# A change to a kernel

A Trainium2 kernel in raw Bass. Each change is traced through the code before it is run; then its result is given, and at the end why.

## The inputs

From the reference program:

~~~python
kernel_name = 'mk_gnn_ffn_d2_gnn_r16_ba2c1b'
~~~

The reference program's inputs, by name, type and shape:

~~~text
x: float32 [3125, 512]
src: int32 [50000]
dst: int32 [50000]
L0_gnn_Ws: float32 [8, 512, 64]
L0_gnn_Wb: float32 [8, 64]
L0_gnn_a_w: float32 [8, 128]
L0_gnn_a_b: float32 [8]
L0_ffn_Wr: float32 [512, 8]
L0_ffn_W1: float32 [8, 512, 128]
L0_ffn_b1: float32 [8, 128]
L0_ffn_W2: float32 [8, 128, 512]
L0_ffn_b2: float32 [8, 512]
L1_gnn_W_l: float32 [512, 512]
L1_gnn_W_r: float32 [512, 512]
L1_gnn_b: float32 [512]
L1_ffn_gate_w: float32 [64, 512]
L1_ffn_w1: float32 [64, 512, 256]
L1_ffn_w3: float32 [64, 512, 256]
L1_ffn_w2: float32 [64, 256, 512]
L1_ffn_sw1: float32 [512, 512]
L1_ffn_sw3: float32 [512, 512]
L1_ffn_sw2: float32 [512, 512]
~~~

## The kernel

This version passes the check below. Parts that the changes do not touch are left out, as marked.

~~~python
from contextlib import ExitStack
import numpy as np
import concourse.bass as bass
from concourse import mybir
ALU = mybir.AluOpType
ACT = mybir.ActivationFunctionType
AX = mybir.AxisListType
F32 = mybir.dt.float32
BF16 = mybir.dt.bfloat16
I32 = mybir.dt.int32
U32 = mybir.dt.uint32
ds = bass.ds
P = 128
N = 3125
D = 512
KT = D // P
NT = -(-N // P)
NP = NT * P
# ... lines 19 to 33 left out
EXW = H0 + 1
EPS = 1e-5
E0, F0, CAP0 = 8, 128, 256
E1, F1, TOP, CAP1 = 64, 256, 2, 1024
ROUTE_SCALE = 2.5
NOV = (N * TOP) // P
NI1 = E1 + NOV
assert NI1 <= P and NET % EC == 0 and ER <= P and NET * P >= E
def pairs(eng, count, body):
    for u in range(2):
        body(u, 0, u)
    with eng.Fori(1, count // 2) as k:
        for u in range(2):
# ... lines 47 to 52 stand in the diff
def last(n):
    return isinstance(n, int) and n == NT - 1
class Chain:
    def __init__(self, eng, sem, base=0):
        self.eng, self.sem, self.base, self.n = eng, sem, base, 0
    def __call__(self, ins):
        self.n += 1
        ins.then_inc(self.sem, 1)
        self.eng.wait_ge(self.sem, self.base + self.n)
class Phase:
    def __init__(self, nc, name):
# ... lines 64 to 69 left out
    def sb(self, name, shape, dt=F32):
        return self.ctx.enter_context(self.nc.sbuf_tensor(f"{self.name}_{name}", shape, dt))
    def ps(self, name, shape, dt=F32):
        return self.ctx.enter_context(self.nc.psum_tensor(f"{self.name}_{name}", shape, dt))
    def sem(self, name):
        s = self.ctx.enter_context(self.nc.semaphore(f"{self.name}_{name}"))
        self.sems.append(s.num)
        return s
    def gather_sem(self, name):
        return self.nc.alloc_semaphore(f"{self.name}_{name}")
# ... lines 80 to 83 left out
                def _(g):
                    for n in sorted(counted):
                        if n - 1 not in counted:
                            end = n
                            while end in counted:
                                end += 1
                            g.sem_clear(range(n, end))
# ... lines 91 to 96 left out
class Norm:
    def __init__(self, p, nc):
        self.nc = nc
        self.st = p.sb("ln_st", [P, 6])
        self.mv = p.sb("ln_mv", [P, 2])
        self.sd = p.sb("ln_sd", [P, 2])
        self.junk = p.sb("ln_junk", [P, 1])
# ... lines 104 to 106 left out
    def vector(self, v, n, x, out, done):
        ch, vv = Chain(v, self.chain, n * 3), self.nc.vector
# ... lines 109 to 111 left out
        vv.tensor_scalar(self.sd[:, 0:1], self.mv[:, 1:2], EPS, None, ALU.add).then_inc(self.var, 1)
        v.wait_ge(self.root, n + 1)
        ch(vv.reciprocal(self.sd[:, 1:2], self.sd[:, 1:2]))
        vv.tensor_scalar(out, x, self.mv[:, 0:1], self.sd[:, 1:2], ALU.subtract, ALU.mult).then_inc(done, 1)
# ... lines 116 to 118 left out
def build(nc, a, out, stop):
    dram = lambda name, shape, dt=F32: nc.dram_tensor(name, shape, dt, kind="Internal").ap()
# ... lines 121 to 124 left out
    xmid = dram("xmid", [NP, D])
    tab1 = dram("tab1", [NP, D + E0])
    sid = dram("sid", [E0, CAP0], I32)
    tab2 = dram("tab2", [NP, D])
    tab3 = dram("tab3", [NP, D])
    xsh = dram("xsh", [NP, D])
    ys = dram("ys", [NI1 * P, D])
    with ExitStack() as top:
        sb = lambda name, shape, dt=F32: top.enter_context(nc.sbuf_tensor(name, shape, dt))
        K = Shared()
        K.ident = sb("ident", [P, P])
        K.iota = sb("iota", [P, P])
        K.ones = sb("ones", [P, P])
        K.part = sb("part", [P, 1])
        K.src = sb("src_of_item", [P, NIT * SUP], I32)
        K.rel = sb("rel_of_item", [P, NIT * SUP])
        K.blk = sb("blk_of_item", [1, NIT], I32)
        K.junk = sb("junk", [P, D])
        K.xsup = sb("xsup", [1, NX], I32)
        phase_project(nc, K, a, tab0, tabs, esrc, edst)
        phase_tables(nc, K, esrc, edst)
        with nc.sbuf_tensor("acc", [P, NT, D + EXW], F32) as acc:
            with nc.sbuf_tensor("ex", [P, NIT * SUP, EXW], F32) as ex:
                phase_scores(nc, K, tab0, tabs, edst, ex)
                phase_aggregate(nc, K, "g0", tab0, ROW, ex, acc)
            with nc.sbuf_tensor("logits0", [P, NT, E0], F32) as lg:
                phase_attend(nc, K, a, acc, xmid, tab1, lg)
                phase_route0(nc, K, lg, tab1, sid)
        phase_experts0(nc, K, a, tab1, sid, xmid)
        if stop == 2:
            return phase_copy(nc, K, xmid, out)
        phase_norm2(nc, K, xmid, tab2)
        K.mv = sb("ln_mv3", [P, NT, 2])
        with nc.sbuf_tensor("acc1", [P, NT, D + 1], F32) as acc:
            phase_aggregate(nc, K, "g1", tab2, D, None, acc)
            phase_sage(nc, K, a, acc, tab2, xmid, K.mv)
        if stop == 3:
            return phase_copy(nc, K, xmid, out)
        K.slot = sb("slot_of_item", [P, NI1], I32)
        K.ovf = sb("ovf", [1, P], I32)
        K.nov = sb("nov", [1, 1], I32)
        K.pair = sb("pair_slot", [P, NT, TOP], I32)
        K.gate = sb("pair_gate", [P, NT, TOP])
        with nc.sbuf_tensor("scores1", [P, NT, E1], F32) as sc:
            phase_shared(nc, K, a, xmid, tab3, xsh, sc)
            phase_route1(nc, K, sc)
        phase_experts1(nc, K, a, tab3, ys)
        phase_combine(nc, K, xsh, ys, out)
def phase_project(nc, K, a, tab0, tabs, esrc, edst):
    with Phase(nc, "pj") as p:
        w = p.sb("w", [P, KT, D + 2 * H0])
        aw = p.sb("aw", [P, H0, 2 * HD])
        prod = p.sb("prod", [P, D])
# ... lines 178 to 181 left out
        xt = p.sb("xt", [P, 2, D])
        xn = p.sb("xn", [P, 2, D])
# ... lines 184 to 187 left out
        psT = [p.ps(f"psT{u}", [P, D]) for u in range(2)]
# ... lines 189 to 192 left out
        wl = p.sem("wl")
# ... lines 194 to 196 left out
        xl = [p.sem(f"xl{u}") for u in range(2)]
        normed = p.sem("normed")
        turned = p.sem("turned")
# ... lines 200 to 203 left out
        vch = p.sem("vch")
# ... lines 205 to 207 left out
        def _(g):
            nc.gpsimd.memset(K.ident[:], 0.0).then_inc(idz, 1)
# ... lines 210 to 220 left out
        def _(s):
# ... lines 222 to 228 left out
            def load(n, k, u):
                wait(s, normed, n - 1)
                rows = TAIL if last(n) else P
                src = a["x"][n * P:N, :] if last(n) else a["x"][ds(n * P, P), :]
                s.dma_start(xt[0:rows, u, :], src).then_inc(xl[u], 16)
            pairs(s, NT, load)
        @b.scalar
        def _(c):
# ... lines 237 to 249 left out
            def step(n, k, u):
                if not last(n):
                    ln.scalar(c, n + 1)
                c.wait_ge(turned, n + 1)
                nc.scalar.activation(xnT[:, u, :], psT[u][:], ACT.Copy).then_inc(turned_sb, 1)
                if not (isinstance(n, int) and n == 0):
                    store(n - 1, k + u - 1, 1 - u)
# ... lines 257 to 282 left out
        def _(v):
# ... lines 284 to 307 left out
            def step(n, k, u):
                if not last(n):
                    norm(n + 1, k + u, 1 - u)
                evacuate(n, k, u)
            norm(0, 0, 0)
            pairs(v, NT, step)
def phase_tables(nc, K, esrc, edst):
    with Phase(nc, "tb") as p:
# ... lines 316 to 333 left out
        psX = p.ps("psX", [P, D])
        psY = p.ps("psY", [P, D])
# ... lines 336 to 339 left out
        turned = p.sem("turned")
        gat = p.gather_sem("gat")
        xin = p.sem("xin")
        vch = p.sem("vch")
# ... lines 344 to 349 left out
        def _(s):
            s.dma_start(rowi[:, 0], tiles(flat(esrc))).then_inc(ld, 16)
            s.dma_start(rowi[:, 1], tiles(flat(edst)[SUP * P:SUP * P + ESLOT])).then_inc(ld, 16)
            with nc.allow_non_contiguous_dma(reason="one word per super tile"):
                s.dma_start(b0i[:], edst[1:1 + NSUP, 0:1].rearrange("s o -> o s")).then_inc(ld, 16)
        @b.gpsimd
        def _(g):
            nc.gpsimd.iota(xlow[:], [[0, 1]], base=P, channel_multiplier=P,
                           allow_small_or_imprecise_dtypes=True).then_inc(lowr, 1)
            g.wait_ge(xin, 1)
            g.indirect_dma_start(xi[:, 0, :], None, esrc, bass.IndirectOffsetOnAxis(xsti[:, 2:3], 0)).then_inc(gat, 16)
            g.indirect_dma_start(xi[:, 1, :], None, edst, bass.IndirectOffsetOnAxis(xsti[:, 3:4], 0)).then_inc(gat, 16)
            g.wait_ge(gat, 32)
# ... lines 363 to 425 left out
def phase_scores(nc, K, tab0, tabs, edst, ex):
    NI = NIT * SUP
    with Phase(nc, "sc") as p:
# ... lines 429 to 447 left out
        psT = [p.ps(f"psT{u}", [P, D]) for u in range(2)]
# ... lines 449 to 457 left out
        def _(s):
            s.dma_start(tT[:], tab0[:, D + H0:ROW].rearrange("(t p) h -> p t h", p=P)).then_inc(ld, 16)
            for j in range(3):
                s.dma_start(di[:, j], tiles(flat(edst)[SUP * P - 1 + j:SUP * P - 1 + j + ESLOT])).then_inc(ld, 16)
        @b.gpsimd
        def _(g):
            for j in range(NET):
                g.indirect_dma_start(S[:, j, :], None, tabs,
                                     bass.IndirectOffsetOnAxis(K.src[:, j:j + 1], 0)).then_inc(got, 16)
            g.wait_ge(got, 16 * NET)
# ... lines 468 to 553 left out
            def step(n, k, u):
                if not isinstance(n, int) or n < NIT - 1:
                    onehot(n + 1, k, 1 - u)
                tcopy(n, k, u)
# ... lines 558 to 609 left out
GQ = 4
def phase_aggregate(nc, K, name, table, row, ex, acc):
    with Phase(nc, name) as p:
# ... lines 613 to 617 left out
        got = [p.gather_sem(f"got{q}") for q in range(GQ)]
# ... lines 619 to 658 left out
        def _(v):
# ... lines 660 to 683 left out
            def step(n, k, q):
                if not isinstance(n, int) or n < NIT - 1:
                    prep(n + 1, k + (q + 1) // GQ, (q + 1) % GQ)
                add(n, k, q)
# ... lines 688 to 695 left out
        def _(s):
            s.dma_start(out, src[0:N]).then_inc(d, 16)
            s.wait_ge(d, 16)
# ... lines 699 to 702 left out
def phase_attend(nc, K, a, acc, xmid, tab1, lg):
    with Phase(nc, "at") as p:
        wr = p.sb("wr", [P, KT, E0])
        xt = p.sb("xt", [P, 2, D])
        x1 = p.sb("x1", [P, 2, D])
        den = p.sb("den", [P, NT, H0])
        xn = p.sb("xn", [P, 2, D])
        xnT = p.sb("xnT", [P, 2, D])
        psT = [p.ps(f"psT{u}", [P, D]) for u in range(2)]
        psL = [p.ps(f"psL{u}", [P, D]) for u in range(2)]
        ln = Norm(p, nc)
        wl = p.sem("wl"); normed = p.sem("normed"); turned = p.sem("turned"); copied = p.sem("copied")
        prod = p.sem("prod"); read = p.sem("read"); vch = p.sem("vch"); dch = p.sem("dch")
        xl = [p.sem(f"xl{u}") for u in range(2)]
        st = [p.sem(f"st{u}") for u in range(2)]
        b = p.block(K.counted)
        @b.sync
        def _(s):
            s.dma_start(wr[:], a["L0_ffn_Wr"].rearrange("(kt p) e -> p kt e", p=P)).then_inc(wl, 16)
            def load(n, k, u):
                wait(s, normed, n - 1)
                s.dma_start(xt[0:rows_of(n), u, :], tile_rows(a["x"], n)).then_inc(xl[u], 16)
            pairs(s, NT, load)
        @b.scalar
        def _(c):
            def step(n, k, u):
                ln.scalar(c, n)
                c.wait_ge(normed, n + 1)
                c.dma_start(xmid[ds(n * P, P), :], x1[:, u, :]).then_inc(st[u], 16)
                c.dma_start(tab1[ds(n * P, P), 0:D], xn[:, u, :]).then_inc(st[u], 16)
                c.wait_ge(turned, n + 1)
                nc.scalar.activation(xnT[:, u, :], psT[u][:], ACT.Copy).then_inc(copied, 1)
# ... lines 735 to 753 left out
        def _(v):
# ... lines 755 to 769 left out
            def step(n, k, u):
                if not last(n):
                    norm(n + 1, k + u, 1 - u)
                v.wait_ge(prod, n + 1)
                vv.tensor_scalar(lg[:, ds(n, 1), :].rearrange("p o e -> p (o e)"), psL[u][:, 0:E0], 0.0, None,
                                 ALU.add).then_inc(read, 1)
# ... lines 776 to 778 left out
def phase_route0(nc, K, lg, tab1, sid):
# ... lines 780 to 782 left out
    with Phase(nc, "r0") as p:
# ... lines 784 to 809 left out
        ps = [p.ps(f"ps{u}", [P, D]) for u in range(4)]
# ... lines 811 to 815 left out
        def _(g):
            nc.gpsimd.affine_select(out=tri[:], in_=K.ones[:], compare_op=ALU.is_gt, fill=0.0, base=0,
                                    pattern=[[1, P]], channel_multiplier=-1).then_inc(g1, 1)
            nc.gpsimd.iota(tio[:], [[1, NT]], base=0, channel_multiplier=0,
                           allow_small_or_imprecise_dtypes=True).then_inc(g1, 1)
        @b.sync
        def _(s):
            s.wait_ge(dd, 1)
            s.dma_start(tab1[:, D:D + E0].rearrange("(t p) e -> p t e", p=P), v_[:]).then_inc(st, 16)
            s.wait_ge(dd, 2)
            s.dma_start(sid.rearrange("e (a b) -> a e b", b=S), idi[:]).then_inc(st, 16)
            s.wait_ge(st, 32)
        @b.scalar
        def _(c):
            c.wait_ge(ex, 1)
            nc.scalar.activation(v_[:], v_[:], ACT.Exp).then_inc(xe, 1)
        flat = lambda t: t[:].rearrange("p t e -> p (t e)")
        @b.tensor
        def _(t):
# ... lines 835 to 841 left out
            def count(n, k, u):
# ... lines 843 to 861 left out
        def _(v):
# ... lines 863 to 889 left out
            def step(n, k, u):
# ... lines 891 to 937 left out
def phase_experts0(nc, K, a, tab1, sid, xmid):
# ... lines 939 to 941 left out
    with Phase(nc, "e0") as p:
# ... lines 943 to 945 left out
        w2 = p.sb("w2", [F0, E0, D])
        b1 = p.sb("b1", [F0, E0])
        b2 = p.sb("b2", [P, E0, D])
        xT = p.sb("xT", [P, 2, KT, CAP0])
        hT = p.sb("hT", [F0, 2, CAP0])
        y = p.sb("y", [P, 2, HC, D])
        psT = [p.ps(f"psT{u}", [P, D]) for u in range(4)]
        psH = [p.ps(f"psH{u}", [P, D]) for u in range(2)]
        psY = [p.ps(f"psY{u}", [P, D]) for u in range(2)]
        il = p.sem("il"); wl = p.sem("wl"); got = p.gather_sem("got"); turned = p.sem("turned"); cop = p.sem("cop")
        hd = p.sem("hd"); act = p.sem("act"); yd = p.sem("yd"); yb = p.sem("yb"); yr = p.sem("yr"); sca = p.gather_sem("sca")
# ... lines 957 to 984 left out
        def _(t):
# ... lines 986 to 988 left out
            for e in range(E0):
# ... lines 990 to 1003 left out
                for c in range(HC):
                    wait(t, yb, HC * e + c - 1)
                    tens.matmul(psY[c][:], hT[:, u, c * P:(c + 1) * P], w2[:, e, :],
                                start=True, stop=True).then_inc(yd, 1)
        @b.scalar
        def _(c_):
            for e in range(E0):
                u = e % 2
                for c in range(HC):
                    c_.wait_ge(turned, HC * e + c + 1)
                    wait(c_, hd, e - 1)
                    nc.scalar.activation(xT[:, u, :, c * P:(c + 1) * P],
                                         psT[2 * u + c][:].rearrange("p (k t) -> p k t", k=KT), ACT.Copy).then_inc(cop, 1)
                c_.wait_ge(hd, e + 1)
                wait(c_, yd, HC * (e - 1))
                nc.scalar.activation(hT[:, u, :], psH[u][:, 0:CAP0], ACT.Gelu, bias=b1[:, e:e + 1]).then_inc(act, 1)
# ... lines 1020 to 1025 left out
        def _(v):
            for e in range(E0):
                for c in range(HC):
                    v.wait_ge(yd, HC * e + c + 1)
                    wait(v, sca, 16 * HC * (e - 1))
                    nc.vector.tensor_tensor(y[:, e % 2, c, :], psY[c][:], b2[:, e, :], ALU.add).then_inc(yb, 1)
def phase_norm2(nc, K, xmid, tab2):
    with Phase(nc, "n2") as p:
        xt = p.sb("xt", [P, 2, D])
        xn = p.sb("xn", [P, 2, D])
        ln = Norm(p, nc)
        normed = p.sem("normed")
        xl = [p.sem(f"xl{u}") for u in range(2)]
        st = [p.sem(f"st{u}") for u in range(2)]
        b = p.block(K.counted)
        @b.sync
        def _(s):
            def load(n, k, u):
                wait(s, normed, n - 1)
                s.dma_start(xt[:, u, :], xmid[ds(n * P, P), :]).then_inc(xl[u], 16)
            pairs(s, NT, load)
        @b.scalar
        def _(c):
            def step(n, k, u):
                ln.scalar(c, n)
                c.wait_ge(normed, n + 1)
                c.dma_start(tab2[ds(n * P, P), :], xn[:, u, :]).then_inc(st[u], 16)
            pairs(c, NT, step)
            for u in range(2):
                c.wait_ge(st[u], 16 * ((NT + 1 - u) // 2))
        @b.vector
        def _(v):
            def step(n, k, u):
                v.wait_ge(xl[u], k * 16 + 16)
                wait(v, st[u], k * 16)
                ln.vector(v, n, xt[:, u, :], xn[:, u, :], normed)
            pairs(v, NT, step)
def phase_sage(nc, K, a, acc, tab2, xmid, mv):
    with Phase(nc, "sg") as p:
        w = p.sb("w", [P, 2 * KT, D])
        bb = p.sb("bb", [P, D])
        deg = p.sb("deg", [P, NT, 1])
        xt = p.sb("xt", [P, 2, D])
        xn = p.sb("xn", [P, 2, 2, D])
        xT = p.sb("xT", [P, 2, 2 * KT, P])
        h = p.sb("h", [P, 2, D])
        sg = p.sb("sg", [P, 2, D])
        x3 = p.sb("x3", [P, 2, D])
        bst = p.sb("bst", [P, 6])
        junk = p.sb("junk", [P, 1])
        bmv = p.sb("bmv", [P, 2])
        psT = [p.ps(f"psT{u}", [P, D]) for u in range(4)]
        psH = [p.ps(f"psH{u}", [P, D]) for u in range(2)]
        wl = p.sem("wl"); md = p.sem("md"); turned = p.sem("turned"); cop = p.sem("cop"); prod = p.sem("prod")
        hs = p.sem("hs"); sgd = p.sem("sgd"); xd = p.sem("xd"); vch = p.sem("vch"); dch = p.sem("dch"); fin = p.sem("fin")
        vf = p.sem("vf")
        xl = [p.sem(f"xl{u}") for u in range(2)]
        nl = [p.sem(f"nl{u}") for u in range(2)]
        st = [p.sem(f"st{u}") for u in range(2)]
        b = p.block(K.counted)
        @b.sync
        def _(s):
            s.dma_start(w[:, 0:KT], a["L1_gnn_W_l"].rearrange("(k p) d -> p k d", p=P)).then_inc(wl, 16)
            s.dma_start(w[:, KT:], a["L1_gnn_W_r"].rearrange("(k p) d -> p k d", p=P)).then_inc(wl, 16)
            s.dma_start(bb[:], a["L1_gnn_b"].partition_broadcast(P)).then_inc(wl, 16)
            def load(n, k, u):
                wait(s, turned, n - 1)
                s.dma_start(xn[:, u, 1, :], tab2[ds(n * P, P), :]).then_inc(nl[u], 16)
                wait(s, xd, n - 1)
                s.dma_start(xt[:, u, :], xmid[ds(n * P, P), :]).then_inc(xl[u], 16)
            pairs(s, NT, load)
# ... lines 1097 to 1113 stand in the diff
                c.wait_ge(st[u], 16 * ((NT + 1 - u) // 2))
# ... lines 1115 to 1134 stand in the diff
            d = Chain(v, dch)
# ... lines 1136 to 1163 stand in the diff
def phase_shared(nc, K, a, xmid, tab3, xsh, sc):
    with Phase(nc, "sh") as p:
        w13 = p.sb("w13", [P, 2, KT, D])
        w2 = p.sb("w2", [P, KT, D])
        gw = p.sb("gw", [E1, D])
        gT = p.sb("gT", [P, KT, E1])
        xt = p.sb("xt", [P, 3, D])
        xn = p.sb("xn", [P, 2, D])
        xT = p.sb("xT", [P, 2, KT, P])
        sg = p.sb("sg", [P, 2, D])
        hh = p.sb("hh", [P, 2, D])
        hT = p.sb("hT", [P, 2, KT, P])
        z = p.sb("z", [P, 2, D])
        psT = p.ps("psT", [P, D])
        psU = p.ps("psU", [P, D])
# ... lines 1179 to 1181 left out
        psY = p.ps("psY", [P, D])
        wl = p.sem("wl"); nd = p.sem("nd"); turned = p.sem("turned"); cop = p.sem("cop"); ab = p.sem("ab")
        sgd = p.sem("sgd"); hd = p.sem("hd"); ht = p.sem("ht"); hc = p.sem("hc"); yd = p.sem("yd"); zd = p.sem("zd")
        scd = p.sem("scd"); gt = p.sem("gt"); gc = p.sem("gc"); vch = p.sem("vch")
        xl = [p.sem(f"xl{u}") for u in range(2)]
# ... lines 1187 to 1190 left out
        def _(s):
            s.dma_start(gw[:], a["L1_ffn_gate_w"]).then_inc(wl, 16)
            for j, nm in enumerate(("L1_ffn_sw1", "L1_ffn_sw3")):
                s.dma_start(w13[:, j], a[nm].rearrange("(k p) d -> p k d", p=P)).then_inc(wl, 16)
            s.dma_start(w2[:], a["L1_ffn_sw2"].rearrange("(k p) d -> p k d", p=P)).then_inc(wl, 16)
            def load(n, k, u):
                wait(s, zd, n - 1)
                s.dma_start(xt[:, u, :], xmid[ds(n * P, P), :]).then_inc(xl[u], 16)
            pairs(s, NT, load)
        @b.scalar
        def _(c):
            c.wait_ge(gt, 1)
            nc.scalar.activation(gT[:], psG[:, 0:KT * E1].rearrange("p (k e) -> p k e", k=KT), ACT.Copy).then_inc(gc, 1)
            def step(n, k, u):
                c.wait_ge(nd, n + 1)
                c.dma_start(tab3[ds(n * P, P), :], xn[:, u, :]).then_inc(sn[u], 16)
                c.wait_ge(turned, n + 1)
                nc.scalar.activation(xT[:, u], psT[:].rearrange("p (k t) -> p k t", k=KT), ACT.Copy).then_inc(cop, 1)
                c.wait_ge(ab, n + 1)
                wait(c, hd, n - 1)
                nc.scalar.activation(sg[:, u, :], psA[u][:], ACT.Sigmoid)
                nc.scalar.activation(sc[:, ds(n, 1), :].rearrange("p o e -> p (o e)"), psG[:, 0:E1],
                                     ACT.Sigmoid).then_inc(sgd, 1)
                c.wait_ge(ht, n + 1)
                nc.scalar.activation(hT[:, u], psU[:].rearrange("p (k t) -> p k t", k=KT), ACT.Copy).then_inc(hc, 1)
# ... lines 1216 to 1218 left out
            c.wait_ge(sgd, NT)
# ... lines 1220 to 1223 left out
        def _(t):
# ... lines 1225 to 1230 left out
            def up(n, k, u):
# ... lines 1232 to 1253 left out
            def step(n, k, u):
                up(n, k, u)
                down(n, k, u)
            pairs(t, NT, step)
        @b.vector
        def _(v):
            vv = nc.vector
            def norm(n, k, u):
                v.wait_ge(xl[u], k * 16 + 16)
                wait(v, sn[u], k * 16)
                mean = K.mv[:, ds(n, 1), 0:1].rearrange("p o d -> p (o d)")
                rstd = K.mv[:, ds(n, 1), 1:2].rearrange("p o d -> p (o d)")
                vv.tensor_scalar(xn[:, u, :], xt[:, u, :], mean, rstd, ALU.subtract, ALU.mult).then_inc(nd, 1)
            def step(n, k, u):
# ... lines 1268 to 1279 left out
def phase_route1(nc, K, sc):
# ... lines 1281 to 1283 left out
    with Phase(nc, "r1") as p:
# ... lines 1285 to 1291 left out
        within = p.sb("within", [P, NT, E1])
# ... lines 1293 to 1298 left out
        ovi = p.sb("ovi", [P, E1])
        ovx = p.sb("ovx", [P, E1])
# ... lines 1301 to 1306 left out
        item = p.sb("item", [P, NT, TOP])
# ... lines 1308 to 1316 left out
        ps = [p.ps(f"ps{u}", [P, D]) for u in range(4)]
        psI = p.ps("psI", [P, D])
        psT = p.ps("psT", [P, D])
# ... lines 1320 to 1323 left out
        def _(g):
            nc.gpsimd.affine_select(out=tri[:], in_=K.ones[:], compare_op=ALU.is_gt, fill=0.0, base=0,
                                    pattern=[[1, P]], channel_multiplier=-1).then_inc(g1, 1)
            nc.gpsimd.iota(tio[:], [[1, NT], [0, TOP]], base=0, channel_multiplier=0,
                           allow_small_or_imprecise_dtypes=True).then_inc(g1, 1)
        @b.tensor
        def _(t):
# ... lines 1331 to 1353 left out
            tens.transpose(psT[:, 0:NI1], idf[:], K.ident[0:NI1, 0:NI1]).then_inc(vt, 1)
        @b.vector
        def _(v):
# ... lines 1357 to 1381 left out
            for c in range(CH):
                v.wait_ge(vt, 1 + c)
                vv.tensor_copy(within[:, c * TC:(c + 1) * TC, :].rearrange("p t e -> p (t e)"), ps[0][:, 0:TC * E1])
                vv.tensor_copy(tot[:, :, c * TC:(c + 1) * TC],
                               ps[1][:, 0:TC * E1].rearrange("p (t e) -> p e t", e=E1)).then_inc(tv, 1)
            v.wait_ge(tv, CH + 1)
            fl = lambda t: t[:].rearrange("p e t -> p (e t)")
            ch(vv.tensor_tensor_scan(fl(inc), fl(keep), fl(tot), 0.0, ALU.mult, ALU.add))
            ch(vv.tensor_scalar(n_e[:], inc[:, :, NT - 1], float(CAP1), None, ALU.min))
            ch(vv.tensor_tensor(inc[:], inc[:], tot[:], ALU.subtract))
            ch(vv.tensor_tensor(within[:], within[:], inc[:].rearrange("p e t -> p t e"), ALU.add))
            ch(vv.tensor_scalar(n_e[:], n_e[:], -1.0, None, ALU.add))
            ch(vv.tensor_copy(ni[:, 0], n_e[:]))
            ch(vv.tensor_single_scalar(ni[:, 1], ni[:, 0], 7, ALU.arith_shift_right))
# ... lines 1396 to 1403 stand in the diff
            v.wait_ge(vt, CH + 1)
            ch(vv.tensor_copy(K.ovf[:], ps[2][0:1, 0:P]))
            for k in range(TOP):
                ch(vv.tensor_tensor(both[:], oh[:, k], within[:], ALU.mult))
                ch(vv.tensor_reduce(pos[:, :, k], both[:], AX.X, ALU.add))
                ch(vv.tensor_tensor(both[:], oh[:, k], ovx[:].unsqueeze(1).to_broadcast([P, NT, E1]), ALU.mult))
                ch(vv.tensor_reduce(ovb[:, :, k], both[:], AX.X, ALU.add))
            ch(vv.tensor_copy(qi[:, 0], pos[:]))
            ch(vv.tensor_single_scalar(qi[:, 1], qi[:, 0], 7, ALU.arith_shift_right))
            ch(vv.tensor_single_scalar(qi[:, 2], qi[:, 0], P - 1, ALU.bitwise_and))
# ... lines 1414 to 1416 left out
            ch(vv.tensor_scalar(tmp[:], tmp[:], float(E1 - 1), None, ALU.add))
            ch(vv.tensor_tensor(tmp[:], tmp[:], exf[:], ALU.subtract))
            ch(vv.tensor_tensor(tmp[:], tmp[:], far[:], ALU.mult))
            ch(vv.tensor_tensor(item[:], tmp[:], exf[:], ALU.add))
            ch(vv.tensor_scalar(valid[:], pos[:], float(CAP1), None, ALU.is_lt))
            ch(vv.tensor_scalar(tmp[:], item[:], float(P), None, ALU.mult))
            ch(vv.tensor_tensor(tmp[:], tmp[:], qf[:, 1], ALU.add))
            ch(vv.tensor_tensor(tmp[:], tmp[:], valid[:], ALU.mult))
            ch(vv.tensor_scalar(tmp[:], tmp[:], float(NI1 * P - 1), None, ALU.min))
# ... lines 1426 to 1429 left out
            ch(vv.tensor_tensor(item[:], item[:], valid[:], ALU.add))
            fi = item[:].rearrange("p t k -> p (t k)")
            lo = qf[:, 1].rearrange("p t k -> p (t k)")
            ti = tio[:].rearrange("p t k -> p (t k)")
            def pairo(n, k, u):
                wait(v, om, n - 1)
                vv.tensor_scalar(oa[:, u, :], K.iota[:, 0:NI1], fi[:, ds(n, 1)], None, ALU.is_equal)
                vv.tensor_scalar(ob[:, u, 0, :], K.iota[:], lo[:, ds(n, 1)], K.part[:], ALU.is_equal, ALU.mult)
                vv.tensor_scalar(ob[:, u, 1, :], K.iota[:], lo[:, ds(n, 1)], ti[:, ds(n, 1)], ALU.is_equal,
                                 ALU.mult).then_inc(od, 1)
            pairs(v, NT * TOP, pairo)
            v.wait_ge(om, NT * TOP)
            ch(vv.tensor_scalar(idf[:], psI[0:NI1, P:2 * P], float(P), None, ALU.mult))
            vv.tensor_tensor(idf[:], idf[:], psI[0:NI1, 0:P], ALU.add).then_inc(oc, 1)
# ... lines 1444 to 1553 stand in the diff
        g = p.sb("g", [P, 2, TOP, D])
        o = p.sb("o", [P, 2, D])
        zl = [p.sem(f"zl{u}") for u in range(2)]
        got = [p.gather_sem(f"got{u}") for u in range(2)]
        st = [p.sem(f"st{u}") for u in range(2)]
        half = p.sem("half"); od = p.sem("od")
        b = p.block(K.counted)
        @b.sync
        def _(s):
            def load(n, k, u):
                wait(s, od, n - 1)
                s.dma_start(z[:, u, :], xsh[ds(n * P, P), :]).then_inc(zl[u], 16)
            pairs(s, NT, load)
        @b.gpsimd
        def _(q):
            for n in range(NT):
                wait(q, od, n - 1)
                for k in range(TOP):
                    q.indirect_dma_start(g[:, n % 2, k, :], None, ys,
                                         bass.IndirectOffsetOnAxis(K.pair[:, n, k:k + 1], 0)).then_inc(got[n % 2], 16)
        @b.scalar
        def _(c):
            def store(n, k, u):
                c.wait_ge(od, n + 1)
                c.dma_start(tile_rows(out, n), o[0:rows_of(n), u, :]).then_inc(st[u], 16)
            pairs(c, NT, store)
            for u in range(2):
                c.wait_ge(st[u], 16 * ((NT + 1 - u) // 2))
        @b.vector
        def _(v):
            def step(n, k, u):
                v.wait_ge(zl[u], k * 16 + 16)
                v.wait_ge(got[u], k * 32 + 32)
                wait(v, st[u], k * 16)
# ... lines 1588 to 1603 left out
    return run(nc, [arrays], core_ids=[0]).results[0]["out_x"]
~~~

## The check

Each version is built for the chip and then run in the instruction-level simulator with its race detector on. The run must end, and the outputs must be finite and agree with the reference within bounds. A version can fail by a data race, a semaphore race, a deadlock, NaN or inf, wrong values, a read of memory that it has not written, or a refusal by the build. The simulator fills memory that was never written with NaN and refuses most reads of bytes that still belong to an earlier tile.

## Change 1, to the kernel above

~~~diff
--- before.py
+++ after.py
@@ -47,6 +47,24 @@
             body(k * 2 + u, k, u)
     if count % 2:
         body(count - 1, count // 2, 0)
+def skewed(eng, count, skew, body, unroll=2, total=None):
+    first = -(-(skew + 2) // unroll)
+    for n in range(first * unroll):
+        body(n, n // unroll, n % unroll)
+    turns = count // unroll if total is None else total
+    with eng.Fori(first, turns) as k:
+        for u in range(unroll):
+            body(k * unroll + u, k, u)
+    if total is None:
+        for n in range(turns * unroll, count + skew):
+            body(n, n // unroll, n % unroll)
+    else:
+        for u in range(skew):
+            body(total * unroll + u, total, u)
+def back(n, k, u, j):
+    return n - j, k + (u - j) // 2, (u - j) % 2
+def within(n, count):
+    return not isinstance(n, int) or 0 <= n < count
 def wait(eng, sem, value):
     if not isinstance(value, int) or value > 0:
         eng.wait_ge(sem, value)
@@ -1097,17 +1115,23 @@
         @b.scalar
         def _(c):
             def step(n, k, u):
-                c.wait_ge(turned, n + 1)
-                for j in range(2):
-                    ins = nc.scalar.activation(xT[:, u, j * KT:(j + 1) * KT, :],
-                                               psT[2 * u + j][:].rearrange("p (k t) -> p k t", k=KT), ACT.Copy)
-                ins.then_inc(cop, 1)
-                c.wait_ge(hs, n + 1)
-                wait(c, xd, n - 1)
-                nc.scalar.activation(sg[:, u, :], h[:, u, :], ACT.Sigmoid).then_inc(sgd, 1)
-                c.wait_ge(xd, n + 1)
-                c.dma_start(xmid[ds(n * P, P), :], x3[:, u, :]).then_inc(st[u], 16)
-            pairs(c, NT, step)
+                if within(n, NT):
+                    c.wait_ge(turned, n + 1)
+                    wait(c, prod, n - 1)
+                    for j in range(2):
+                        ins = nc.scalar.activation(xT[:, u, j * KT:(j + 1) * KT, :],
+                                                   psT[2 * u + j][:].rearrange("p (k t) -> p k t", k=KT), ACT.Copy)
+                    ins.then_inc(cop, 1)
+                m, km, um = back(n, k, u, 1)
+                if within(m, NT):
+                    c.wait_ge(hs, m + 1)
+                    wait(c, xd, m - 1)
+                    nc.scalar.activation(sg[:, um, :], h[:, um, :], ACT.Sigmoid).then_inc(sgd, 1)
+                m, km, um = back(n, k, u, 2)
+                if within(m, NT):
+                    c.wait_ge(xd, m + 1)
+                    c.dma_start(xmid[ds(m * P, P), :], x3[:, um, :]).then_inc(st[um], 16)
+            skewed(c, NT, 2, step)
             c.wait_ge(vf, 1)
             nc.scalar.activation(mv[:, :, 1:2], mv[:, :, 1:2], ACT.Sqrt).then_inc(fin, 1)
             for u in range(2):
@@ -1115,20 +1139,25 @@
         @b.tensor
         def _(t):
             t.wait_ge(wl, 48)
-            def tile(n, k, u):
-                t.wait_ge(md, n + 1)
-                t.wait_ge(nl[u], k * 16 + 16)
-                for j in range(2):
-                    for kt in range(KT):
-                        ins = nc.tensor.transpose(psT[2 * u + j][:, kt * P:(kt + 1) * P],
-                                                  xn[:, u, j, kt * P:(kt + 1) * P], K.ident[:])
-                ins.then_inc(turned, 1)
-                t.wait_ge(cop, n + 1)
-                wait(t, hs, n - 1)
-                for kt in range(2 * KT):
-                    ins = nc.tensor.matmul(psH[u][:], xT[:, u, kt, :], w[:, kt, :], start=(kt == 0), stop=(kt == 2 * KT - 1))
-                ins.then_inc(prod, 1)
-            pairs(t, NT, tile)
+            def step(n, k, u):
+                if within(n, NT):
+                    t.wait_ge(md, n + 1)
+                    t.wait_ge(nl[u], k * 16 + 16)
+                    wait(t, cop, n - 1)
+                    for j in range(2):
+                        for kt in range(KT):
+                            ins = nc.tensor.transpose(psT[2 * u + j][:, kt * P:(kt + 1) * P],
+                                                      xn[:, u, j, kt * P:(kt + 1) * P], K.ident[:])
+                    ins.then_inc(turned, 1)
+                m, km, um = back(n, k, u, 1)
+                if within(m, NT):
+                    t.wait_ge(cop, m + 1)
+                    wait(t, hs, m - 1)
+                    for kt in range(2 * KT):
+                        ins = nc.tensor.matmul(psH[um][:], xT[:, um, kt, :], w[:, kt, :],
+                                               start=(kt == 0), stop=(kt == 2 * KT - 1))
+                    ins.then_inc(prod, 1)
+            skewed(t, NT, 1, step)
         @b.vector
         def _(v):
             vv = nc.vector
@@ -1136,28 +1165,30 @@
             d(vv.tensor_scalar(deg[:], acc[:, :, D:D + 1], 1.0, None, ALU.max))
             d(vv.reciprocal(deg[:], deg[:]))
             v.wait_ge(wl, 48)
-            def mean(n, k, u):
-                wait(v, turned, n - 1)
-                vv.tensor_scalar(xn[:, u, 0, :], acc[:, ds(n, 1), 0:D].rearrange("p o d -> p (o d)"),
-                                 deg[:, ds(n, 1), :].rearrange("p o d -> p (o d)"), None, ALU.mult).then_inc(md, 1)
             def step(n, k, u):
-                if not last(n):
-                    mean(n + 1, k + u, 1 - u)
-                v.wait_ge(prod, n + 1)
-                vv.tensor_tensor(h[:, u, :], psH[u][:], bb[:], ALU.add).then_inc(hs, 1)
-                v.wait_ge(sgd, n + 1)
-                ch = Chain(v, vch, n * 4)
-                ch(vv.tensor_tensor(sg[:, u, :], sg[:, u, :], h[:, u, :], ALU.mult))
-                v.wait_ge(xl[u], k * 16 + 16)
-                wait(v, st[u], k * 16)
-                vv.tensor_tensor(x3[:, u, :], sg[:, u, :], xt[:, u, :], ALU.add).then_inc(xd, 1)
-                v.wait_ge(xd, n + 1)
-                ch(vv.bn_stats(bst[:], x3[:, u, :]))
-                vv.tensor_scalar(junk[:], bst[:, 0:1], 1.0, None, ALU.mult)
-                ch(vv.bn_aggr(bmv[:], bst[:]))
-                ch(vv.tensor_scalar(mv[:, ds(n, 1), :].rearrange("p o d -> p (o d)"), bmv[:], 0.0, None, ALU.add))
-            mean(0, 0, 0)
-            pairs(v, NT, step)
+                if within(n, NT):
+                    wait(v, turned, n - 1)
+                    vv.tensor_scalar(xn[:, u, 0, :], acc[:, ds(n, 1), 0:D].rearrange("p o d -> p (o d)"),
+                                     deg[:, ds(n, 1), :].rearrange("p o d -> p (o d)"), None, ALU.mult).then_inc(md, 1)
+                m, km, um = back(n, k, u, 2)
+                if within(m, NT):
+                    v.wait_ge(prod, m + 1)
+                    wait(v, sgd, m - 1)
+                    vv.tensor_tensor(h[:, um, :], psH[um][:], bb[:], ALU.add).then_inc(hs, 1)
+                m, km, um = back(n, k, u, 3)
+                if within(m, NT):
+                    v.wait_ge(sgd, m + 1)
+                    ch = Chain(v, vch, m * 4)
+                    ch(vv.tensor_tensor(sg[:, um, :], sg[:, um, :], h[:, um, :], ALU.mult))
+                    v.wait_ge(xl[um], km * 16 + 16)
+                    wait(v, st[um], km * 16)
+                    vv.tensor_tensor(x3[:, um, :], sg[:, um, :], xt[:, um, :], ALU.add).then_inc(xd, 1)
+                    v.wait_ge(xd, m + 1)
+                    ch(vv.bn_stats(bst[:], x3[:, um, :]))
+                    vv.tensor_scalar(junk[:], bst[:, 0:1], 1.0, None, ALU.mult)
+                    ch(vv.bn_aggr(bmv[:], bst[:]))
+                    ch(vv.tensor_scalar(mv[:, ds(m, 1), :].rearrange("p o d -> p (o d)"), bmv[:], 0.0, None, ALU.add))
+            skewed(v, NT, 3, step)
             vv.tensor_scalar(mv[:, :, 1:2], mv[:, :, 1:2], EPS, None, ALU.add).then_inc(vf, 1)
             v.wait_ge(fin, 1)
             d(vv.reciprocal(mv[:, :, 1:2], mv[:, :, 1:2]))
@@ -1396,8 +1427,10 @@
             ch(vv.tensor_copy(ovt[:], ni[:, 1]))
             ch(vv.tensor_scalar(ovt[:], ovt[:], 0.0, None, ALU.max))
             ch(vv.tensor_tensor_scan(ovi[:], ovt[:], zero[:], 0.0, ALU.add, ALU.add))
+            ch(vv.tensor_scalar(ovx[0:1, 0:1], ovi[0:1, E1 - 1:E1], float(E1 - 1), None, ALU.add))
+            ch(vv.tensor_copy(K.nov[:], ovx[0:1, 0:1]))
+            ch(vv.tensor_single_scalar(K.nov[:], K.nov[:], 2, ALU.arith_shift_right))
             ch(vv.tensor_tensor(ovx[:], ovi[:], ovt[:], ALU.subtract))
-            ch(vv.tensor_copy(K.nov[:], ovi[0:1, E1 - 1:E1]))
             ch(vv.tensor_scalar(zero[:], ovi[:], K.part[:], None, ALU.is_le))
             ch(vv.tensor_reduce(oq[:], zero[:], AX.X, ALU.add))
             vv.tensor_scalar(oq[:], oq[:], float(E1 - 1), None, ALU.min).then_inc(tv, 1)
@@ -1444,110 +1477,174 @@
             v.wait_ge(vt, CH + 2)
             ch(vv.tensor_copy(K.slot[:], psT[:, 0:NI1]))
 def phase_experts1(nc, K, a, tab3, ys):
+    NW = 4
+    FT = F1 // P
     with Phase(nc, "e1") as p:
-        NG, NW = 4, 2
-        g = p.sb("g", [P, NG, D])
+        g = p.sb("g", [P, NW, D])
         w13 = p.sb("w13", [P, NW, KT, 2 * F1])
-        w2 = p.sb("w2", [P, NW, F1 // P, D])
+        w2 = p.sb("w2", [P, NW, FT, D])
         xT = p.sb("xT", [P, 2, KT, P])
         sg = p.sb("sg", [P, 2, F1])
         hh = p.sb("hh", [P, 2, F1])
-        hT = p.sb("hT", [P, 2, F1 // P, P])
-        y = p.sb("y", [P, 2, D])
-        psX = p.ps("psX", [P, D])
+        hT = p.sb("hT", [P, 2, FT, P])
+        y = p.sb("y", [P, NW, D])
+        fin = p.sb("fin", [1, 1])
+        psX = [p.ps(f"psX{u}", [P, D]) for u in range(2)]
         psH = [p.ps(f"psH{u}", [P, D]) for u in range(2)]
-        psU = p.ps("psU", [P, D])
+        psU = [p.ps(f"psU{u}", [P, D]) for u in range(2)]
         psY = [p.ps(f"psY{u}", [P, D]) for u in range(2)]
-        got = [p.gather_sem(f"got{q}") for q in range(NG)]
+        got = [p.gather_sem(f"got{q}") for q in range(NW)]
         wl = [p.sem(f"wl{q}") for q in range(NW)]
-        st = [p.sem(f"st{u}") for u in range(2)]
-        turned = p.sem("turned"); cop = p.sem("cop"); up = p.sem("up"); sgd = p.sem("sgd"); hd = p.sem("hd")
-        ht = p.sem("ht"); hc = p.sem("hc"); yd = p.sem("yd"); yc = p.sem("yc"); vch = p.sem("vch")
+        vl = [p.sem(f"vl{q}") for q in range(NW)]
+        st = [p.sem(f"st{q}") for q in range(NW)]
+        turned = p.sem("turned")
+        cop = p.sem("cop")
+        up = p.sem("up")
+        sgd = p.sem("sgd")
+        hd = p.sem("hd")
+        ht = p.sem("ht")
+        hc = p.sem("hc")
+        yd = p.sem("yd")
+        yc = p.sem("yc")
+        vch = p.sem("vch")
         b = p.block(K.counted)
-        def load(s, n, u, e):
-            wait(s, yd, n - 1)
+        def turns(eng):
+            return eng.value_load(K.nov[0:1, 0:1], min_val=E1 // NW - 1, max_val=NI1 // NW - 1)
+        def prev(n, k, q, j):
+            return n - j, k + (q - j) // NW, (q - j) % NW
+        def n_ok(n, q, j):
+            if ended[0]:
+                return q < j
+            return not isinstance(n, int) or n >= j
+        ended = [False]
+        def run(eng, skew, step):
+            nt = turns(eng)
+            first = 2
+            for n in range(first * NW):
+                step(n, n // NW, n % NW)
+            with eng.Fori(first, nt + 1) as k:
+                for q in range(NW):
+                    step(k * NW + q, k, q)
+            ended[0] = True
+            for q in range(skew):
+                step(nt * NW + (NW + q), nt + 1, q)
+            ended[0] = False
+            return nt
+        def load(s, n, k, q, e):
+            wait(s, up, n - NW + 1)
             for j, nm in enumerate(("L1_ffn_w1", "L1_ffn_w3")):
-                s.dma_start(w13[:, u, :, j * F1:(j + 1) * F1],
-                            a[nm][ds(e, 1)].rearrange("o (k p) f -> p (o k) f", p=P)).then_inc(wl[u], 16)
-            s.dma_start(w2[:, u], a["L1_ffn_w2"][ds(e, 1)].rearrange("o (k p) d -> p (o k) d", p=P)).then_inc(wl[u], 16)
+                s.dma_start(w13[:, q, :, j * F1:(j + 1) * F1],
+                            a[nm][ds(e, 1)].rearrange("o (k p) f -> p (o k) f", p=P)).then_inc(wl[q], 16)
+            wait(s, yd, n - NW + 1)
+            s.dma_start(w2[:, q], a["L1_ffn_w2"][ds(e, 1)].rearrange("o (k p) d -> p (o k) d", p=P)).then_inc(vl[q], 16)
         @b.sync
         def _(s):
-            pairs(s, E1, lambda n, k, u: load(s, n, u, n))
-            with s.Fori(E1 // 2, NI1 // 2) as k:
-                for u in range(2):
-                    e = s.value_load(K.ovf[0:1, ds(k * 2 + (u - E1), 1)], min_val=0, max_val=E1 - 1)
-                    load(s, k * 2 + u, u, e)
+            for q in range(NW):
+                load(s, q, 0, q, q)
+            with s.Fori(1, E1 // NW) as k:
+                for q in range(NW):
+                    load(s, k * NW + q, k, q, k * NW + q)
+            with s.Fori(E1 // NW, turns(s) + 1) as k:
+                for q in range(NW):
+                    e = s.value_load(K.ovf[0:1, ds(k * NW + (q - E1), 1)], min_val=0, max_val=E1 - 1)
+                    load(s, k * NW + q, k, q, e)
         @b.gpsimd
-        def _(q):
-            for n in range(NI1):
-                wait(q, turned, n - NG + 1)
-                q.indirect_dma_start(g[:, n % NG, :], None, tab3,
-                                     bass.IndirectOffsetOnAxis(K.slot[:, n:n + 1], 0)).then_inc(got[n % NG], 16)
-        def quads(body):
-            def run(eng):
-                for q in range(4):
-                    body(eng, q, 0, q)
-                with eng.Fori(1, NI1 // 4) as k:
-                    for q in range(4):
-                        body(eng, k * 4 + q, k, q)
-            return run
+        def _(g_):
+            def gather(n):
+                wait(g_, turned, n - NW + 1)
+                g_.indirect_dma_start(g[:, n % NW, :], None, tab3,
+                                      bass.IndirectOffsetOnAxis(K.slot[:, n:n + 1], 0)).then_inc(got[n % NW], 16)
+            for n in range(E1):
+                gather(n)
+            nt = turns(g_)
+            for k in range(E1 // NW, NI1 // NW):
+                with g_.If(nt > k - 1):
+                    for q in range(NW):
+                        gather(k * NW + q)
         @b.tensor
         def _(t):
             tens = nc.tensor
-            def item(t, n, k, q):
+            def step(n, k, q):
                 u = q % 2
-                t.wait_ge(got[q], k * 16 + 16)
-                for kt in range(KT):
-                    ins = tens.transpose(psX[:, kt * P:(kt + 1) * P], g[:, q, kt * P:(kt + 1) * P], K.ident[:])
-                ins.then_inc(turned, 1)
-                t.wait_ge(cop, n + 1)
-                t.wait_ge(wl[u], k * 96 + (48 if q < 2 else 96))
-                wait(t, hd, n - 1)
-                for kt in range(KT):
-                    ins = tens.matmul(psH[u][:], xT[:, u, kt, :], w13[:, u, kt, :], start=(kt == 0), stop=(kt == KT - 1))
-                ins.then_inc(up, 1)
-                t.wait_ge(hd, n + 1)
-                for c in range(F1 // P):
-                    ins = tens.transpose(psU[:, c * P:(c + 1) * P], hh[:, u, c * P:(c + 1) * P], K.ident[:])
-                ins.then_inc(ht, 1)
-                t.wait_ge(hc, n + 1)
-                wait(t, yc, n - 1)
-                for c in range(F1 // P):
-                    ins = tens.matmul(psY[u][:], hT[:, u, c, :], w2[:, u, c, :], start=(c == 0), stop=(c == F1 // P - 1))
-                ins.then_inc(yd, 1)
-            quads(item)(t)
+                m, km, qm = prev(n, k, q, 1)
+                if n_ok(n, q, 1):
+                    um = qm % 2
+                    t.wait_ge(cop, m + 1)
+                    t.wait_ge(wl[qm], km * 32 + 32)
+                    wait(t, hd, m - 1)
+                    for kt in range(KT):
+                        ins = tens.matmul(psH[um][:], xT[:, um, kt, :], w13[:, qm, kt, :],
+                                          start=(kt == 0), stop=(kt == KT - 1))
+                    ins.then_inc(up, 1)
+                m, km, qm = prev(n, k, q, 2)
+                um = qm % 2
+                if n_ok(n, q, 2):
+                    t.wait_ge(hd, m + 1)
+                    wait(t, hc, m - 1)
+                    for c in range(FT):
+                        ins = tens.transpose(psU[um][:, c * P:(c + 1) * P], hh[:, um, c * P:(c + 1) * P], K.ident[:])
+                    ins.then_inc(ht, 1)
+                if n_ok(n, q, 0):
+                    t.wait_ge(got[q], k * 16 + 16)
+                    wait(t, cop, n - 1)
+                    for kt in range(KT):
+                        ins = tens.transpose(psX[u][:, kt * P:(kt + 1) * P], g[:, q, kt * P:(kt + 1) * P], K.ident[:])
+                    ins.then_inc(turned, 1)
+                if n_ok(n, q, 2):
+                    t.wait_ge(hc, m + 1)
+                    t.wait_ge(vl[qm], km * 16 + 16)
+                    wait(t, yc, m - 1)
+                    for c in range(FT):
+                        ins = tens.matmul(psY[um][:], hT[:, um, c, :], w2[:, qm, c, :], start=(c == 0), stop=(c == FT - 1))
+                    ins.then_inc(yd, 1)
+            run(t, 2, step)
         @b.scalar
         def _(c):
-            def item(c, n, k, q):
-                u = q % 2
-                c.wait_ge(turned, n + 1)
-                nc.scalar.activation(xT[:, u], psX[:].rearrange("p (k t) -> p k t", k=KT), ACT.Copy).then_inc(cop, 1)
-                c.wait_ge(up, n + 1)
-                nc.scalar.activation(sg[:, u, :], psH[u][:, 0:F1], ACT.Sigmoid).then_inc(sgd, 1)
-                c.wait_ge(ht, n + 1)
-                nc.scalar.activation(hT[:, u], psU[:, 0:F1].rearrange("p (c t) -> p c t", t=P), ACT.Copy).then_inc(hc, 1)
-                c.wait_ge(yd, n + 1)
-                if isinstance(n, int):
-                    wait(c, st[u], 16 * (n // 2))
-                else:
-                    c.wait_ge(st[u], k * 32 + 16 * (q // 2))
-                nc.scalar.activation(y[:, u, :], psY[u][:], ACT.Copy).then_inc(yc, 1)
-                c.wait_ge(yc, n + 1)
-                c.dma_start(ys[ds(n * P, P), :], y[:, u, :]).then_inc(st[u], 16)
-            quads(item)(c)
-            for u in range(2):
-                c.wait_ge(st[u], 16 * (NI1 // 2))
+            def step(n, k, q):
+                m, km, qm = prev(n, k, q, 1)
+                um = qm % 2
+                if n_ok(n, q, 1):
+                    c.wait_ge(up, m + 1)
+                    nc.scalar.activation(sg[:, um, :], psH[um][:, 0:F1], ACT.Sigmoid).then_inc(sgd, 1)
+                m, km, qm = prev(n, k, q, 2)
+                um = qm % 2
+                if n_ok(n, q, 2):
+                    c.wait_ge(ht, m + 1)
+                    wait(c, yd, m - 1)
+                    nc.scalar.activation(hT[:, um], psU[um][:, 0:F1].rearrange("p (c t) -> p c t", t=P),
+                                         ACT.Copy).then_inc(hc, 1)
+                if n_ok(n, q, 0):
+                    u = q % 2
+                    c.wait_ge(turned, n + 1)
+                    wait(c, up, n - 1)
+                    nc.scalar.activation(xT[:, u], psX[u][:].rearrange("p (k t) -> p k t", k=KT), ACT.Copy).then_inc(cop, 1)
+                m, km, qm = prev(n, k, q, 3)
+                if n_ok(n, q, 3):
+                    c.wait_ge(yc, m + 1)
+                    c.dma_start(ys[ds(m * P, P), :], y[:, qm, :]).then_inc(st[qm], 16)
+            nt = run(c, 3, step)
+            for q in range(NW):
+                c.wait_ge(st[q], nt * 16 + 16)
+            nc.scalar.activation(fin[:], K.part[0:1, :], ACT.Copy)
         @b.vector
         def _(v):
             vv = nc.vector
-            def item(v, n, k, q):
-                u = q % 2
-                v.wait_ge(sgd, n + 1)
-                ch = Chain(v, vch, n)
-                ch(vv.tensor_tensor(sg[:, u, :], sg[:, u, :], psH[u][:, 0:F1], ALU.mult))
-                wait(v, ht, n - 1)
-                vv.tensor_tensor(hh[:, u, :], sg[:, u, :], psH[u][:, F1:2 * F1], ALU.mult).then_inc(hd, 1)
-            quads(item)(v)
+            def step(n, k, q):
+                m, km, qm = prev(n, k, q, 1)
+                um = qm % 2
+                if n_ok(n, q, 1):
+                    v.wait_ge(sgd, m + 1)
+                    ch = Chain(v, vch, m)
+                    ch(vv.tensor_tensor(sg[:, um, :], sg[:, um, :], psH[um][:, 0:F1], ALU.mult))
+                    wait(v, ht, m - 1)
+                    vv.tensor_tensor(hh[:, um, :], sg[:, um, :], psH[um][:, F1:2 * F1], ALU.mult).then_inc(hd, 1)
+                m, km, qm = prev(n, k, q, 2)
+                um = qm % 2
+                if n_ok(n, q, 2):
+                    v.wait_ge(yd, m + 1)
+                    wait(v, st[qm], km * 16)
+                    vv.tensor_copy(y[:, qm, :], psY[um][:]).then_inc(yc, 1)
+            run(v, 2, step)
 def phase_combine(nc, K, xsh, ys, out):
     with Phase(nc, "cb") as p:
         z = p.sb("z", [P, 2, D])
~~~

### Trace

1. Hunks, in order.
 - New helpers `skewed`, `back`, `within`.
 - `phase_sage` scalar, tensor and vector loops become skewed. They touch psT0-3, psH0-1, xn, xT, h, sg, x3, and semaphores turned, cop, prod, hs, sgd, xd, md, st.
 - `phase_route1`: K.nov becomes (overflow + 63) >> 2, going through ovx[0:1, 0:1].
 - `phase_experts1` is rewritten: 4 weight slots, paired PSUM banks, a runtime trip count, `If` around late gathers, and new semaphores vl and st[4].

2. Do the helpers visit each tile once? NT is 25. Skew 2 gives first = 2: n = 0..3 unrolled, `Fori(2, 12)` covers 4..23, the tail 24..26. Skew 3 gives first = 3: 0..5, 6..23, 24..27. Skew 1 also gives first = 2, tail 24..25. `back(4, 2, 0, 1)` is (3, 1, 1) and `back(24, 12, 0, 3)` is (21, 10, 1); both equal m//2 and m%2. In the loop the smallest m is 6-3 = 3, so `within` returning True there is right. The local `within` tensor lives only in `phase_route1`. The helpers hold.

3. Sage buffers, tile n.
 - psT[2u+j]: `wait(t, cop, n - 1)` means tile n-2 was copied out.
 - xT[u]: `wait(c, prod, n - 1)` means matmul n-2 is done.
 - psH[um]: `wait(t, hs, m - 1)` covers the reader of m-2.
 - h[um]: sigmoid m-2 is covered by `wait(v, sgd, m - 1)`. The Vector multiply of m-2 runs in step m+1 and is waited on by Chain before step m+2 writes h.
 - sg[um]: `wait(c, xd, m - 1)` covers the add of m-2.
 - x3[um]: `wait(v, st[um], km * 16)` covers the store of m-2; bn_stats of m-2 was waited on by its chain.
 - xn: half 0 waits on turned, half 1 is loaded behind `wait(s, turned, n - 1)`.
 Does the multiply see the new h? `v.wait_ge(sgd, m + 1)` follows a sigmoid that waited on `hs`, so yes.

4. Can sage deadlock? Middle trip n = 10. Scalar step 10 needs turned 11 and prod 9 (tensor step 9), then hs 10 from Vector step 11. That step needs turned 10, prod 10 (tensor step 10, which needs cop 10 from scalar step 9) and sgd 8 (scalar step 8), then sgd 9 for tile 8 (scalar step 9). Its st wait is for tile 6, stored in scalar step 8. All are earlier. Scalar's last wait, xd 9, comes from the same Vector step 11.
 Sync `load(10)` issues the xn load before it waits for xd 9; Vector step 11 needs prod 10, and tensor step 10 needs nl for tile 10, already issued. No cycle.
 Tail: scalar n = 26 stores tile 24 on xd 25; Vector reaches it at n = 27. Final st waits are 13*16 and 12*16, matching 13 even and 12 odd tiles. Chain base m*4 has four `ch` calls. Sage drains cleanly.

5. Route1. Is K.nov right? Total overflow ov goes to 63+ov, shifted by 2: ov = 0 gives 15, ov = 48 gives 111 >> 2 = 27. This is the last group of four holding item 63+ov. The sum of (n_e-1) >> 7 cannot exceed 6250//128 = 48, so bounds 15..27 fit `turns`. The value is integral and small, exact in fp32; the shift acts on I32 in place, raw bits. Every operation is chained, and ovx is overwritten afterwards by the subtract, so the borrowed cell leaves no residue. `ch` counts itself, so two more calls shift only later Chain targets. Whether another engine waits on that chain semaphore is in left-out lines.

6. Experts1 space. Added tiles total about 74 KiB per partition, w13 32 KiB the largest; the large acc and score tensors were released. PSUM: psX, psH, psU, psY, two each of one 2 KiB bank, eight in all, exactly the eight banks. Sage's banks belong to its own Phase context. The fit is exact.

7. Does `run` visit the right items? n = 0..7 unrolled, loop k = 2..nt, then an epilogue with n = (nt+1)*4+q. There `n_ok` gives q < j: stage 1 runs only at q = 0, stage 2 at q = 0, 1, stage 3 at q = 0, 1, 2, giving m up to 4*nt+3. `prev` gives k = nt for q < j. For nt = 27 the last store is rows 111*128..14336 = NI1*P, in bounds. Sync covers items 0..63, then k = 16..nt; gpsimd takes group k when `nt > k - 1`. All engines agree on 4*(nt+1) items. With nt = 15 the Sync loop is empty; how the loop construct treats no trips is not printed.

8. Experts1 hazards, item m.
 - w13[q]: `wait(s, up, n - NW + 1)`, so item n-4 is done. Two DMAs give 32 per trip, and `km * 32 + 32` demands both in full. w2[q]: yd likewise, with vl 16 per trip. Only one round per slot is in flight, so no partial completions mix, as the Trainium skill's DMA page warns for shared semaphores.
 - g[q]: turned n-3; got reaches k*16+16.
 - psX[u]: cop n-1; xT[u]: up n-1.
 - psH[um]: hd m-1, which follows both scalar sigmoid and Vector reads. Vector touches the bank only after sgd, so the two never collide on it; the PSUM page makes even read against read an error.
 - sg[um]: the sigmoid has up m+1, whose matmul waited for hd m-1, so the multiply of m-2 is finished.
 - hh[um]: ht m-1. psU[um]: hc m-1. hT[um]: yd m-1. psY[um]: yc m-1.
 - y[qm]: st[qm] at km*16, one store in flight per slot.

9. Experts1 deadlock, n = 20. Tensor: cop 20 (scalar step 19), hd 18, hd 19 (Vector step 19, from sgd 19 at the head of scalar step 19), transposes of 20 with cop 19, then hc 19 from scalar step 20. That step needs up 20 and ht 19, both already issued, and yd 17 (tensor step 18). Its tail needs turned 21, up 19, and yc 18 (Vector step 19, from yd 18 in tensor step 19). Vector step 20 needs sgd 20, ht 18, then yd 19 from tensor step 20 and st for item 14, stored in scalar step 17. Sync for item 20 needs up 17 and yd 17, both long before tensor step 21 uses w13. No cycle. The final wait `nt * 16 + 16` equals nt+1 stores per slot.

10. Are unwritten ys rows gathered? Overflow items are numbered from E1-1 plus offsets, at most 63+ov, inside the computed groups. Invalid pairs are multiplied by `valid` to row 0, which is written. Padding items in the last group have expert indices limited by `E1 - 1`; K.slot covers all NI1 items. The extra `fin` copy reads K.part, set up for the whole kernel; its destination is its own tile.

11. Weighing: no ordering, count or index fault was found. The riskiest access is the combine gather from ys, now only partly written; it is closed by `ch(vv.tensor_single_scalar(K.nov[:], K.nov[:], 2, ALU.arith_shift_right))` together with the +63, which rounds the group count up. Remaining doubt lies in runtime loop bounds and `If` on the engines, whose building rules are not printed. A pass is forecast.

Verdict before the run: it passes the check (chance of passing: 80 in 100).

### Result

The version produced NaN or inf.

~~~text
NonfiniteError: ys has 38400 nan elements, 58.59375% of the runs that the gather moves
~~~

## Trying a fix

38400 NaN elements are 75 rows of `D` = 512, and 75/128 is the printed 58.59375%. The last combine tile, n = 24, has 3125 - 3072 = 53 tokens and 75 padding rows. Its gather still follows 128 indices from `K.pair`. The clamp to `NI1 * P - 1` can change only an index outside the item table, since a real one ends at row 14335; so the padding indices likely all become row 14335, of item 111. Before the change all 112 items were stored. Now the stores stop at item 4*nt+3, so that row is unwritten unless nt = 27; step 10 considered only `valid`. A repair must keep padding from reading unwritten rows of `ys`. Gathering `rows_of(n)` rows does so whatever index padding holds, and keeps the shorter trip count. `tab3` is stored for all tiles, so its gathers need no such cut.

~~~diff
--- before.py
+++ after.py
@@ -1667,6 +1667,6 @@
                 wait(q, od, n - 1)
                 for k in range(TOP):
-                    q.indirect_dma_start(g[:, n % 2, k, :], None, ys,
-                                         bass.IndirectOffsetOnAxis(K.pair[:, n, k:k + 1], 0)).then_inc(got[n % 2], 16)
+                    q.indirect_dma_start(g[0:rows_of(n), n % 2, k, :], None, ys,
+                                         bass.IndirectOffsetOnAxis(K.pair[0:rows_of(n), n, k:k + 1], 0)).then_inc(got[n % 2], 16)
         @b.scalar
         def _(c):
~~~

The last gathers move only 53 real rows, all inside computed items. Each still adds 16, so `got` counts hold. Partitions 53 to 127 of `g` slot 0 keep tile 22's finite data; Vector may compute on them, but the store writes only `rows_of(n)` rows. No space is added. Remaining risks are the left-out arithmetic of combine, an indirect transfer on 53 partitions, and a later value or race fault hidden by the NaN. A pass is likely. Chance of passing: 84 in 100.

The patched version passed the check.

The pass confirms that keeping padding rows out of the last gather cures the fault for the check (the patched version was not run on a chip). It does not confirm which index padding holds; the try guessed that from left-out lines. The patch adds no order and gives up no overlap or part of the change. The index arithmetic is another place: a mask there could send padding pairs to row 0, which is always written. Row 14335 is only the end of the item table: a full item 111 would take at least 6144 + 6 + 128 = 6278 real pairs, and there are 6250. "step 10 considered only `valid`" is too narrow: step 10 also bounded overflow items by 63+ov.

## Why change 1 failed

The deciding rule is the stated one of the check: memory that was never written holds NaN, so a gather may name a row only if some store fills it. The old `phase_experts1` met it for any index in the table, through `quads`, with `Fori(1, NI1 // 4)`, and the final wait `16 * (NI1 // 2)`.

A chip likely suffers nothing (not run): the store takes `o[0:rows_of(n), u, :]`, and VectorE lanes are independent per partition, so leftover bytes should stay in padding rows. The combine arithmetic is left out.

On a chip. Only the checker objects to this; by the code and the pages no harm to the result on a chip follows (not run).

The trace in hindsight. Step 10 asked the right question and closed it wrongly. "Invalid pairs are multiplied by `valid` to row 0" treats every pair that is not real as failing `pos < CAP1`, and "at most 63+ov" covers only real tokens. Padding tokens were never considered, though the gather had no `rows_of` cut while the store of `o` had one.

The printed `min` was the clue: it stands after the multiply by `valid` and leaves every real index as it is, so it is there for something else. Step 11 named the right access but closed it with the rounding of K.nov, which protects only real items.

Step 6 is also loose: 74 KiB is about the phase's whole tile set. The growth is 16 KiB in w13, 8 in w2 and 4 in y, 28 KiB besides the four-byte `fin`. Step 2's smallest m of 3 does not hold for the scalar loop: with skew 2 that loop starts at n = 4, so m goes down to 4 - 2 = 2, and `within` returning True is still right.

To carry over. When a change makes a loop that filled a DRAM table stop early, trace the index of every gathered row, padding tokens and clamp targets included, and check that each is still written.
